# A change to a kernel

A Trainium2 kernel in raw Bass. Each change is traced through the code before it is run; then its result is given, and at the end why.

## The inputs

From the reference program:

~~~python
kernel_name = 'mk_adj_resnorm_d1_adj_r2_e34f85'
_drawn_inputs = setup_inputs
def setup_inputs(seed: int=0):
    np.random.seed(seed)
    _w = jnp.asarray
    def _rec_inputs():
        import jax
        import jax.numpy as jnp
        _gk = jax.random.key(seed)
        x = 7.22e-05 + 1 * jax.random.normal(jax.random.fold_in(_gk, 1), (8, 1024, 256), jnp.float32)
        _a = jax.random.bernoulli(jax.random.fold_in(_gk, 2), 0.00390625, (1024, 1024))
        _a = jnp.logical_or(_a, jnp.swapaxes(_a, -1, -2))
        _a = jnp.logical_or(_a, jnp.eye(1024, dtype=bool))
        _af = _a.astype(jnp.float32)
        _af = _af * jax.random.uniform(jax.random.fold_in(_gk, 3), (1024, 1024), jnp.float32, 0.05, 0.00390622)
        adj = _af
        return (x, adj)
    x, adj = _rec_inputs()
    def _L0_gnn_setup():
        import jax, jax.numpy as jnp
        import numpy as np
        B, N, D, T = (64, 128, 256, 3)
        def _lin(v, W, b):
            return jnp.einsum('...i,oi->...o', v, W) + b
        key = jax.random.key(seed)
        ks = jax.random.split(key, 12)
        s2 = 1.0 / np.sqrt(2 * D)
        s1 = 1.0 / np.sqrt(D)
        return {'x': jax.random.normal(ks[0], (B, N, D), jnp.float32), 'in_mat': jax.random.uniform(ks[1], (N, N), jnp.float32) / N, 'out_mat': jax.random.uniform(ks[2], (N, N), jnp.float32) / N, 'w3_w': jax.random.normal(ks[3], (D, 2 * D), jnp.float32) * s2, 'w3_b': jnp.zeros((D,), jnp.float32), 'u3_w': jax.random.normal(ks[4], (D, D), jnp.float32) * s1, 'u3_b': jnp.zeros((D,), jnp.float32), 'w4_w': jax.random.normal(ks[5], (D, 2 * D), jnp.float32) * s2, 'w4_b': jnp.zeros((D,), jnp.float32), 'w5_w': jax.random.normal(ks[6], (D, 2 * D), jnp.float32) * s2, 'w5_b': jnp.zeros((D,), jnp.float32), 'u5_w': jax.random.normal(ks[7], (D, D), jnp.float32) * s1, 'u5_b': jnp.zeros((D,), jnp.float32)}
    _L0_gnn_all = _L0_gnn_setup()
    _L0_gnn_in = {k: v for k, v in _L0_gnn_all.items() if k in ('w3_w', 'w3_b', 'u3_w', 'u3_b', 'w4_w', 'w4_b', 'w5_w', 'w5_b', 'u5_w', 'u5_b')}
    del _L0_gnn_all
    return {'x': x, 'adj': adj, 'L0_gnn_w3_w': _L0_gnn_in['w3_w'], 'L0_gnn_w3_b': _L0_gnn_in['w3_b'], 'L0_gnn_u3_w': _L0_gnn_in['u3_w'], 'L0_gnn_u3_b': _L0_gnn_in['u3_b'], 'L0_gnn_w4_w': _L0_gnn_in['w4_w'], 'L0_gnn_w4_b': _L0_gnn_in['w4_b'], 'L0_gnn_w5_w': _L0_gnn_in['w5_w'], 'L0_gnn_w5_b': _L0_gnn_in['w5_b'], 'L0_gnn_u5_w': _L0_gnn_in['u5_w'], 'L0_gnn_u5_b': _L0_gnn_in['u5_b']}
def setup_inputs(seed=0):
    import zlib
    import numpy as np
    out = dict(_drawn_inputs(seed))
    spreads = {'L0_gnn_w3_b': (0.0, 0.46),
     'L0_gnn_u3_b': (0.0, 0.407),
     'L0_gnn_w4_b': (0.0, 0.8),
     'L0_gnn_w5_b': (0.0, 0.1),
     'L0_gnn_u5_b': (0.0, 0.1)}
    factors = {'L0_gnn_w3_w': 2.983, 'L0_gnn_w4_w': 7.184}
    for name, (base, spread) in spreads.items():
        noise = np.random.default_rng([zlib.crc32(name.encode()), seed]).standard_normal(out[name].shape)
        drawn = base * np.exp(spread * noise) if base else spread * noise
        out[name] = jnp.asarray(drawn.astype(out[name].dtype))
    for name, factor in factors.items():
        out[name] = (out[name] * factor).astype(out[name].dtype)
    return out
~~~

## The kernel

This version passes the check below. Parts that the changes do not touch are left out, as marked.

~~~python
from contextlib import ExitStack
import concourse.bass as bass
from concourse import mybir
F32 = mybir.dt.float32
F32R = mybir.dt.float32r
ALU = mybir.AluOpType
ACT = mybir.ActivationFunctionType
P = 128
STEPS = 3
EPS = 1e-5
DMA = 16
EXCHANGE = 16 * DMA
FIRST, HOME = 16512, 17920
STREAM, S3, A12, S4 = (0, 0), (0, 1), (1, 0), (1, 1)
TILE = {"B11": 0, "T4": 0, "B21": 1, "T3": 1, "T2": 2, "T1": 3, "B22": 4}
MOVING = ((2, 3), (1, 4))
def gnn_program(nc, x, adj, w3_w, w3_b, u3_w, u3_b, w4_w, w4_b, w5_w, w5_b, u5_w, u5_b, out):
    B, N, D = x.shape
    Q, SQ = 4, 32
    KT = N // P
    DT = D // P
    CH = 512
    CHUNKS = N // CH
    TAIL = CH // P
    KC = KT // 2
    PAIRS = B // 2
    POS = 2 * STEPS
    assert CHUNKS == 2 and DT == 2 and B % 2 == 0 and N % CH == 0
    with ExitStack() as ctx:
        def sb(name, shape, dt=F32):
            return ctx.enter_context(nc.sbuf_tensor(name, shape, dt))
        def sem(name):
            return ctx.enter_context(nc.semaphore(name))
        ident = sb("ident", [P, P])
        bias_in = sb("bias_in", [P, 5, DT])
        bias = sb("bias", [P, 3, DT])
        minus_half = sb("minus_half", [P, KT])
        stats = sb("stats", [P, KT, 6])
        mean2 = sb("mean2", [P, KT])
        minus_mean = sb("minus_mean", [P, KT])
        shift = sb("shift", [P, KT])
        dev = sb("dev", [P, KT])
        sq_dev = sb("sq_dev", [P, KT])
        sum_sq = sb("sum_sq", [P, KT])
        var_eps = sb("var_eps", [P, KT])
        rstd = sb("rstd", [P, KT])
        sigmoid_of = sb("sigmoid_of", [P, KT])
        smalls = 4 * (P + 5 * DT + 3 * DT + 2 * KT + 6 * KT + 8 * KT)
        large_home = sb("large_home", [P, (HOME - FIRST - smalls) // 4])
        adj_ops = sb("adj_ops", [P, 2, 2, KC, CHUNKS, CH], F32R)
        with nc.sbuf_tensor("adjT", [P, KT, CHUNKS, CH], F32) as adjT:
            pass
        adj_sums = sb("adj_sums", [P, KT, CHUNKS, CH], F32R)
        W = ("u3", "w4", "dz", "w5", "u5")
        w_hi = {w: sb(f"{w}T_hi", [P, DT, D], F32R) for w in W}
        w_lo = {w: sb(f"{w}T_lo", [P, DT, D], F32R) for w in W}
        tiles = sb("node_tiles", [P, 5, 2, CH], F32R)
        with nc.sbuf_tensor("weight_rows", [P, 4, 2 * CH], F32) as weight_rows:
            pass
        agg = sb("agg", [P, 2, 2, DT, CH], F32R)
        hT = [sb(f"hT{i}", [P, Q, DT, N // Q]) for i in range(2)]
        rbuf = sb("rbuf", [P, Q, CH])
        h_nodes = sb("h_nodes", [P, Q, DT, KT, SQ])
        x_in = sb("x_in", [P, KT, D])
        x_res = sb("x_res", [P, KT, D])
        held = sb("held", [P, 3, CH])
        saved = [nc.dram_tensor(f"saved_{q}", [P, 2, KC, CH], F32, kind="Internal").ap() for q in ("A11", "A22")]
        slot = [ctx.enter_context(nc.psum_tensor(f"slot{i}", [P, DT, CH], F32)) for i in range(4)]
        X, Z, Y = slot[0][:, 0, :], slot[0][:, 1, :], slot[1][:, 0, :]
        held_1, held_2, held_5 = (held[:, i, :] for i in range(3))
        def halves_of(t):
            return [t.rearrange("p a b -> p (a b)")[:, i * N:(i + 1) * N] for i in range(2)]
        adj_row = halves_of(rbuf[:]) + halves_of(h_nodes[:].rearrange("p i a k d -> p i (a k d)"))
        adj_row += halves_of(x_res[:]) + halves_of(hT[1][:].rearrange("p r a n -> p r (a n)"))
        w_row = {w: weight_rows[:, i, :].rearrange("p (a i) -> p a i", a=DT) for i, w in enumerate(("w3", "w4", "w5"))}
        w_row["dz"] = w_row["w3"]
# ... lines 77 to 89 left out
        s_stored = sem("stored")
        s_end_stored = sem("last_rows_stored")
        s_res_free = sem("x_res_free")
# ... lines 93 to 103 left out
        s_S_hi = sem("adj_sums_hi_ready")
        s_S_lo = sem("adj_sums_lo_ready")
        s_wsum = sem("weight_halves_added")
        s_wdiff = sem("dz_is_w3_minus_w4")
        s_wT = sem("weights_transposed")
        s_w_hi = sem("weights_hi_ready")
        s_w_lo = sem("weights_lo_ready")
        s_bias_in = sem("bias_transposed")
        s_bias = sem("bias_ready")
        s_nat_hi = sem("first_nodes_hi_ready")
        s_nat_lo = sem("first_nodes_lo_ready")
        s_end_V = sem("last_V_done")
        s_end_cand = sem("last_candidate_ready")
        s_end_diff = sem("last_candidate_minus_h")
        s_end_step = sem("last_z_times_difference")
        s_end_h = sem("last_h_updated")
        s_end_T = sem("last_h_transposed")
        s_end_out = sem("last_rows_ready")
        s_A = sem("first_aggregate_done")
        s_P = {m: sem(f"P{m}_done") for m in range(1, 8)}
        s_S = sem("S_done")
        s_R = sem("R_done")
        s_Z = sem("Z_done")
        s_Va = sem("V_of_aggregate_done")
        s_V = sem("V_done")
        s_prep = sem("exchanged")
        s_fin = sem("final_exchanged")
        s_held1 = sem("P1_held")
        s_held2 = sem("U2_held")
        s_held5 = sem("P5_held")
        s_op_hi = {m: sem(f"{m}_hi_ready") for m in TILE}
# ... lines 135 to 138 left out
        s_C22 = sem("C22_whole")
        s_C_hi = [[sem(f"C{c}{a}_hi_ready") for a in range(DT)] for c in range(CHUNKS)]
        s_C_lo = [[sem(f"C{c}{a}_lo_ready") for a in range(DT)] for c in range(CHUNKS)]
        s_h_hi = sem("h_hi_ready")
        s_r = sem("r_ready")
        s_rh_hi = sem("rh_hi_ready")
        s_z = sem("z_ready")
# ... lines 146 to 150 left out
        s_rh_lo = sem("rh_lo_ready")
# ... lines 152 to 155 left out
        s_stat = sem("stats_ready")
# ... lines 157 to 162 left out
        s_shift = sem("shift_ready")
        s_out = sem("out_ready")
        def chunk(i, c):
            return hT[i][:, 2 * c:2 * c + 2, :, :].rearrange("p r a n -> p a r n")
        def like_h(t):
            return t.rearrange("p a (r n) -> p a r n", r=2)
        def gates(c):
            return rbuf[:, 2 * c:2 * c + 2, :]
        def features(t, a):
            return t[:, :, a * P:(a + 1) * P].rearrange("p k (i d) -> p k i d", i=Q)
        def exchanged(a):
            return h_nodes[:, :, a, :, :].rearrange("p i k d -> p k i d")
        def natural(K, a, fresh):
            ks = slice(K * KC, (K + 1) * KC)
            return (features(x_in[:], a) if fresh else exchanged(a))[:, ks]
        def by_feature(t):
            return t.rearrange("p (k i d) -> p k i d", k=KC, i=Q)
        def operand(m, low):
            return by_feature(tiles[:, TILE[m], low, :])
        def moving(c, low):
            return tiles[:, MOVING[c][low], :, :]
        def rh_part(c, low, last):
            return moving(c, low) if last else agg[:, c, low]
        def wide(ps):
            return ps[:].rearrange("p a n -> p (a n)")
        def home(q, low):
            return adj_ops[:, q[0], low, :, q[1], :]
        def whole_home(q):
            return adj_ops[:, q[0], :, :, q[1], :].bitcast(F32)
        def adj_slot(j):
            return slot[j] if j < 4 else slot[2 + j % 2]
        def turned(j, h):
            return wide(adj_slot(j)).rearrange("p (k r q) -> p k r q", r=Q, q=SQ)[:, h * KC:(h + 1) * KC]
        def first_columns(low, j, h):
            return adj_ops[:, h, low].rearrange("p k c (r j q) -> p k (c r) j q", r=2, j=KT)[:, :, :, j]
        def whole_columns(j, h):
            ks = slice(h * KC, (h + 1) * KC)
            return adjT[:, ks].rearrange("p k c (r j q) -> p k (c r) j q", r=2, j=KT)[:, :, :, j]
        def last_h(c, a):
            i = 2 * c + a
            return h_nodes[:].rearrange("p i a k d -> p (i a k d)")[:, i * CH:(i + 1) * CH]
        def nth(g, c):
            return 2 * g + c + 1
        def nth4(g, c, a):
            return 4 * g + 2 * c + a + 1
        def turns(eng, turn):
            turn(0, 0, first=True)
            with eng.Fori(0, PAIRS - 1) as p:
                for pos in range(1, POS):
                    turn(p, pos)
                turn(p + 1, 0)
            for pos in range(1, POS):
                turn(PAIRS - 1, pos, last=True)
        def kind(pos, first, last):
            return (pos == 0 and not first) or pos == POS - 1, pos in (0, POS - 1), not (last and pos == POS - 1)
        block = ctx.enter_context(nc.Block())
        @block.sync
        def _(sp):
            def nat(t, n):
                rows = t[n:n + 1, :, :] if isinstance(n, int) else t[bass.ds(n, 1), :, :]
                return rows.rearrange("b (k p) d -> p (b k) d", p=P)
            def last_rows(t, c, h):
                return t[B - 1, :, :].rearrange("(t h c n) d -> h c n t d", t=TAIL, h=2, c=CHUNKS)[h][c]
            def last_tiles(c, h):
                return x_in[h * P // 2:(h + 1) * P // 2, c * TAIL:(c + 1) * TAIL, :]
            def load_adj(j):
                sp.dma_start(adj_row[j], adj[j * P:(j + 1) * P, :]).then_inc(s_adj[j], DMA)
            def load_x_in(n):
                sp.dma_start(x_in[:], nat(x, n)).then_inc(s_xin, DMA)
            def load_x_res(n):
                sp.dma_start(x_res[:], nat(x, n)).then_inc(s_xres, DMA)
            def exchange_to_nodes(done, n, moved):
                for c in range(CHUNKS):
                    sp.wait_ge(done, nth(n, c))
                    for r in (2 * c, 2 * c + 1):
                        for i in range(Q):
                            sp.dma_start(h_nodes[r * SQ:(r + 1) * SQ, i, :, :, :].rearrange("p a k d -> p (a k d)"),
                                         rbuf[i * SQ:(i + 1) * SQ, r, :]).then_inc(moved, DMA)
            def exchange_to_features(i_h, blocks, n):
                for half_ in range(2):
                    sp.wait_ge(s_blocks, nth(n, half_))
                    for i in (2 * half_, 2 * half_ + 1):
                        for r in range(Q):
                            sp.dma_start(hT[i_h][i * SQ:(i + 1) * SQ, r, :, :].rearrange("p a n -> p (a n)"),
                                         blocks[r * SQ:(r + 1) * SQ, i, :]).then_inc(s_prep, DMA)
            for j in range(KC):
                load_adj(j)
            x_0 = nat(x, 0)
            sp.dma_start(x_in[:, 0:KC, :], x_0[:, 0:KC, :]).then_inc(s_x_half, DMA)
            sp.dma_start(x_in[:, KC:KT, :], x_0[:, KC:KT, :]).then_inc(s_xin, DMA)
            for j in range(KC, KT):
                load_adj(j)
# ... lines 255 to 262 left out
            def turn(p, pos, first=False, last=False):
# ... lines 264 to 271 left out
                if last and pos == 1:
                    sp.wait_ge(s_op_lo["B22"], g)
                    for c in range(CHUNKS):
                        for h in range(2):
                            sp.dma_start(last_tiles(c, h), last_rows(x, c, h)).then_inc(s_xin, DMA)
                if not prepare:
                    sp.wait_ge(s_res_free, n + 1)
                    load_x_res(n)
                if final:
# ... lines 281 to 284 left out
                    exchange_to_nodes(s_blocks, g + 1, s_prep)
                if final and prepare:
                    sp.wait_ge(s_prep, EXCHANGE * (g + 2))
                    load_x_res(n)
                if prepare and not first:
                    sp.wait_ge(s_P[4], g)
                    sp.dma_start(whole_home(STREAM), saved[0]).then_inc(s_A11, DMA)
                if pos == 1 and not last:
                    sp.wait_ge(s_op_lo["B22"], g)
                    load_x_in(2 * p + 2)
                if pos == POS - 1 and not last:
                    sp.wait_ge(s_op_lo["B22"], g + 1)
                    load_x_in(2 * p + 3)
            turns(sp, turn)
            for c in range(CHUNKS):
                sp.wait_ge(s_out, B + c)
                if c == 1:
                    sp.wait_ge(s_end_out, 1)
                for h in range(2):
                    sp.dma_start(last_rows(out, c, h), last_tiles(c, h)).then_inc(s_end_stored, DMA)
            sp.wait_ge(s_end_stored, DMA * 2 * CHUNKS)
            sp.wait_ge(s_stored, DMA * (B - 1))
        @block.gpsimd
        def _(pool):
            nc.gpsimd.memset(ident[:], 0.0).then_inc(s_ident0, 1)
            nc.gpsimd.memset(minus_half[:], -0.5).then_inc(s_half, 1)
            pool.wait_ge(s_ident0, 1)
            nc.gpsimd.affine_select(out=ident[:], in_=ident[:], compare_op=ALU.not_equal, fill=1.0, base=0,
                                    pattern=[[-1, P]], channel_multiplier=1).then_inc(s_ident, 1)
            for i, b in enumerate((w3_b, u3_b, w4_b, w5_b, u5_b)):
                pool.dma_start(bias_row[i * DT:(i + 1) * DT, :], b.rearrange("(a p) -> a p", p=P)).then_inc(s_b, DMA)
            nc.gpsimd.memset(large_home[:], 0.0).then_inc(s_res_free, 1)
            pool.wait_ge(s_half, 1)
            def rows(m, ks):
                pool.wait_ge(s_var, m + 1)
                nc.gpsimd.tensor_tensor(rstd[:, ks], var_eps[:, ks], minus_half[:, ks], ALU.pow).then_inc(s_rstd, 1)
                pool.wait_ge(s_mean, m + 1)
                pool.wait_ge(s_rstd, m + 1)
                nc.gpsimd.tensor_tensor(shift[:, ks], minus_mean[:, ks], rstd[:, ks], ALU.mult).then_inc(s_shift, 1)
            def normalise_and_store(n):
                rows(n, slice(0, KT))
                pool.wait_ge(s_shift, n + 1)
                for k in range(KT):
                    row = nc.gpsimd.tensor_scalar(x_res[:, k, :], x_res[:, k, :], rstd[:, k:k + 1], shift[:, k:k + 1],
                                                  ALU.mult, ALU.add)
                row.then_inc(s_out, 1)
                pool.wait_ge(s_out, n + 1)
                pool.dma_start(out[n, :, :].rearrange("(k p) d -> p k d", p=P), x_res[:]).then_inc(s_stored, DMA)
                pool.wait_ge(s_stored, DMA * (n + 1))
                nc.gpsimd.memset(large_home[:], 0.0).then_inc(s_res_free, 1)
            for n in range(B - 1):
                normalise_and_store(n)
            for c in range(CHUNKS):
                rows(B - 1 + c, slice(c * TAIL, (c + 1) * TAIL))
        @block.tensor
        def _(pe):
            def product(ps, stationary, moving_, opens=True, closes=True, continues=False, outs=range(DT)):
                for a in outs:
                    todo = [(s, m) for k, (m_hi, m_lo) in enumerate(moving_)
                            for s, m in ((stationary(0, k, a), m_hi), (stationary(1, k, a), m_hi),
                                         (stationary(0, k, a), m_lo))]
                    for n, (s, m) in enumerate(todo):
                        last = nc.tensor.matmul(ps[:, a, :], s, m, start=opens and n == 0,
                                                stop=closes and n == len(todo) - 1, skip_group_check=continues)
                return last
            def block_product(ps, m, hi, lo, adds=False):
                node = tiles[:, TILE[m]]
                for k in range(KC):
                    cols = slice(k * P, (k + 1) * P)
                    for n, (low, mov) in enumerate(((0, hi), (1, hi), (0, lo))):
                        last = nc.tensor.matmul(ps, node[:, low, cols], mov[:, k, :], start=not adds and k == n == 0,
                                                stop=k == KC - 1 and n == 2, skip_group_check=adds)
                return last
            def weight(w):
                return lambda low, k, a: (w_hi[w], w_lo[w])[low][:, k, a * P:(a + 1) * P]
            def halves(hi, lo):
                return [(hi[:, k, :], lo[:, k, :]) for k in range(DT)]
            def aggregate(c):
                return halves(agg[:, c, 0], agg[:, c, 1])
            def half_A(c, h, ks=range(KT)):
                def cols(t):
                    return t.rearrange("p (r h n) -> p h r n", r=2, h=2)[:, h]
# ... lines 367 to 375 left out
            def wake_clock(n):
                for _ in range(n):
                    nc.tensor.transpose(slot[0][:, 0, 0:P], ident[:], ident[:])
            def adj_turn(j):
                pe.wait_ge(s_adj[j], DMA)
                if j >= 4:
                    pe.wait_ge(s_adj_lo, 2 * (j - 1 if j >= 6 else 4))
                    pe.wait_ge(s_adj_f, 2 * (j - 2 if j >= 6 else j - 3))
                for k in range(KT):
                    turned_ = nc.tensor.transpose(wide(adj_slot(j))[:, k * P:(k + 1) * P],
                                                  adj_row[j][:, k * P:(k + 1) * P], ident[:])
                    if k % KC == KC - 1:
                        turned_.then_inc(s_adjT, 1)
            def weight_turn(s, ws):
                for i, w in enumerate(ws):
                    for it in range(DT):
                        for ot in range(DT):
                            last = nc.tensor.transpose(slot[s][:, i, it * D + ot * P:it * D + (ot + 1) * P],
                                                       w_row[w][:, ot, it * P:(it + 1) * P], ident[:])
                last.then_inc(s_wT, 1)
# ... lines 396 to 401 left out
            def weights_first():
                pe.wait_ge(s_adj_f, 2 * (KT - 1))
                pe.wait_ge(s_w, 5 * DMA)
                pe.wait_ge(s_wsum, 3)
                weight_turn(2, ("u3", "w4"))
                pe.wait_ge(s_wdiff, 1)
                weight_turn(3, ("dz", "w5"))
            def weights_last():
                pe.wait_ge(s_w_lo, 1)
                pe.wait_ge(s_b, 5 * DMA)
                nc.tensor.transpose(slot[2][:, 1, 0:5 * DT], bias_row, ident[0:5 * DT, 0:5 * DT])
                weight_turn(2, ("u5",))
# ... lines 414 to 429 left out
            def turn(p, pos, first=False, last=False):
                g = POS * p + pos
                prepare = kind(pos, first, last)[2]
                def block_products():
                    pe.wait_ge(s_cand, nth4(g - 1, 0, 0))
                    pe.wait_ge(s_A11, DMA * g)
                    pe.wait_ge(s_op_lo["B11"], g)
                    block_product(X, "B11", home(STREAM, 0), home(STREAM, 1)).then_inc(s_P[1], 1)
                    pe.wait_ge(s_cand, nth4(g - 1, 0, 1))
                    pe.wait_ge(s_op_lo["B21"], g)
                    block_product(Z, "B21", home(A12, 0), home(A12, 1)).then_inc(s_P[2], 1)
# ... lines 441 to 443 left out
                    block_product(X, "T2", S2_hi, S2_lo, adds=True).then_inc(s_P[6], 1)
                    pe.wait_ge(s_cand, nth4(g - 1, 1, 0))
                    pe.wait_ge(s_op_lo["T1"], g)
                    block_product(Y, "T1", S1_hi, S1_lo).then_inc(s_P[5], 1)
# ... lines 448 to 457 left out
                def do_first_R(c):
                    pe.wait_ge(s_w_lo, 3)
                    pe.wait_ge(s_bias_in, 1)
                    pe.wait_ge(s_C_lo[c][0], 1)
                    pe.wait_ge(s_C_lo[c][1], 1)
                    product(slot[2 + c], weight("w4"), aggregate(c), closes=False)
                    pe.wait_ge(s_h_lo, nth(g, c))
                    product(slot[2 + c], weight("u3"), halves(moving(c, 0), moving(c, 1)), opens=False
                            ).then_inc(s_R, 1)
                def do_R(c):
                    pe.wait_ge(s_h_lo, nth(g, c))
                    pe.wait_ge(s_step, nth(g - 1, c))
                    product(slot[2 + c], weight("u3"), halves(moving(c, 0), moving(c, 1)), closes=False
                            ).then_inc(s_S, 1)
                    pe.wait_ge(s_C_lo[c][0], g + 1)
                    pe.wait_ge(s_C_lo[c][1], g + 1)
                    product(slot[2 + c], weight("w4"), aggregate(c), opens=False).then_inc(s_R, 1)
                def do_Z(c):
                    pe.wait_ge(s_r, nth(g, c))
                    product(slot[2 + c], weight("dz"), aggregate(c), opens=False, continues=True).then_inc(s_Z, 1)
                def V_from_aggregate(c):
                    product(slot[c], weight("w5"), aggregate(c), closes=False).then_inc(s_Va, 1)
                def V_from_h(c):
                    ps = slot[c]
                    for k in range(DT):
                        pe.wait_ge(s_rh_lo, nth4(g, c, k))
                        for a in range(DT):
                            for n, (s, low) in enumerate(((w_hi, 0), (w_lo, 0), (w_hi, 1))):
                                last_ = nc.tensor.matmul(ps[:, a, :], s["u5"][:, k, a * P:(a + 1) * P],
                                                         agg[:, c, low, k, :], start=False,
                                                         stop=k == DT - 1 and n == 2)
                    last_.then_inc(s_V, 1)
                def last_V_from_h(c):
                    pe.wait_ge(s_rh_lo, nth4(g, c, 1))
                    for a in range(DT):
                        product(slot[c], weight("u5"), halves(moving(c, 0), moving(c, 1)), opens=False, outs=(a,)
                                ).then_inc(s_end_V, 1)
# ... lines 495 to 518 left out
            def last_h_to_nodes(c, ps):
                for a in range(DT):
                    pe.wait_ge(s_end_h, nth(c, a))
                    for t in range(TAIL):
                        turned_ = nc.tensor.transpose(wide(ps)[:, t * D + a * P:t * D + (a + 1) * P],
                                                      last_h(c, a)[:, t * P:(t + 1) * P], ident[:])
                        if a == DT - 1 and t % 2:
                            turned_.then_inc(s_end_T, 1)
            turns(pe, turn)
        @block.scalar
        def _(act):
            def copy(dst, src):
                return nc.scalar.activation(dst, src, ACT.Copy)
            def normalise(m, t, rows):
                act.wait_ge(s_shift, m + 1)
                for k in rows:
                    row = nc.scalar.activation(t[:, k, :], t[:, k, :], ACT.Identity, scale=rstd[:, k:k + 1],
                                               bias=shift[:, k:k + 1])
                row.then_inc(s_out, 1)
            def adj_hi(j):
                for h in range(2):
                    act.wait_ge(s_adjT, 2 * j + h + 1)
                    copy(first_columns(0, j, h), turned(j, h)).then_inc(s_adj_hi, 1)
            def adj_whole(j):
                for h in range(2):
                    act.wait_ge(s_adj_lo, 2 * j + h + 1)
                    copy(whole_columns(j, h), turned(j, h)).then_inc(s_adj_f, 1)
            def first_nodes_hi(K, loaded):
                act.wait_ge(loaded, DMA)
                copy(tiles[:, 2 * K:2 * K + 2, 0, :].rearrange("p a (k f) -> p k a f", k=KC),
                     x_in[:, K * KC:(K + 1) * KC, :].rearrange("p k (a f) -> p k a f", a=DT)).then_inc(s_nat_hi, 1)
            def weight_hi(s, n, ws):
                act.wait_ge(s_wT, n)
                for k, w in enumerate(ws):
                    last = copy(w_hi[w][:].rearrange("p a o -> p (a o)"), slot[s][:, k, :])
                last.then_inc(s_w_hi, 1)
# ... lines 555 to 570 left out
            def turn(p, pos, first=False, last=False):
# ... lines 572 to 575 left out
                def C_hi(c, a, src):
                    copy(agg[:, c, 0, a, :], src).then_inc(s_C_hi[c][a], 1)
                def h_hi(c):
                    copy(like_h(moving(c, 0)), chunk(i, c)).then_inc(s_h_hi, 1)
                def r(c):
                    act.wait_ge(s_R, nth(g, c))
# ... lines 582 to 587 left out
                    for a in range(DT):
                        gate = nc.scalar.activation(gates(c)[:, a, :], slot[2 + c][:, a, :], ACT.Sigmoid,
                                                    bias=bias[:, 1, a:a + 1])
                    gate.then_inc(s_r, 1)
                def z(c):
                    act.wait_ge(s_Z, nth(g, c))
                    for a in range(DT):
                        gate = nc.scalar.activation(slot[2 + c][:, a, :], slot[2 + c][:, a, :], ACT.Sigmoid,
                                                    bias=bias[:, 0, a:a + 1])
                    gate.then_inc(s_z, 1)
                def rh_hi(c):
                    act.wait_ge(s_rh, nth(g, c))
                    if prepare:
                        act.wait_ge(s_Va, nth(g, c))
                    else:
                        act.wait_ge(s_S, nth(g - 1, c))
                    for k in range(DT):
                        copy(rh_part(c, 0, not prepare)[:, k, :], gates(c)[:, k, :]).then_inc(s_rh_hi, 1)
                def candidate(c, a):
                    return nc.scalar.activation(gates(c)[:, a, :], slot[c][:, a, :], ACT.Tanh, bias=bias[:, 2, a:a + 1])
                def last_candidate(c):
                    for a in range(DT):
                        act.wait_ge(s_end_V, nth(c, a))
                        candidate(c, a).then_inc(s_end_cand, 1)
                def tile_of_S_free(c):
                    if first:
                        act.wait_ge(s_R, nth(g, c))
                    else:
                        act.wait_ge(s_S, nth(g - 1, c))
                def B11_hi():
                    if first:
                        act.wait_ge(s_A, 2)
                    else:
                        act.wait_ge(s_P[4], g)
                    if fresh:
                        act.wait_ge(s_xin, DMA * (2 * p + (2 if pos == 0 else 3)))
                    else:
                        act.wait_ge(s_prep, EXCHANGE * (g + 2))
                    copy(operand("B11", 0), natural(0, 0, fresh)).then_inc(s_op_hi["B11"], 1)
                def T1_T2_hi():
                    tile_of_S_free(0)
                    act.wait_ge(s_T["T1"], g + 1)
                    copy(tiles[:, TILE["T1"], 0, :], held_1).then_inc(s_op_hi["T1"], 1)
                    act.wait_ge(s_T["T2"], g + 1)
                    copy(tiles[:, TILE["T2"], 0, :], held_2).then_inc(s_op_hi["T2"], 1)
                def B21_B22_hi():
                    tile_of_S_free(1)
                    copy(operand("B21", 0), natural(1, 0, fresh)).then_inc(s_op_hi["B21"], 1)
                    copy(operand("B22", 0), natural(1, 1, fresh)).then_inc(s_op_hi["B22"], 1)
# ... lines 637 to 652 left out
                def S4_S1_hi():
                    act.wait_ge(s_A22, DMA)
                    act.wait_ge(s_S_f, 4)
                    copy(home(S4, 0), S4_f).then_inc(s_S_hi, 1)
                    act.wait_ge(s_S_lo, 1)
                    copy(S1_hi, S1_f).then_inc(s_S_hi, 1)
                def S2_hi_():
                    act.wait_ge(s_S_lo, 2)
                    copy(S2_hi, S2_f).then_inc(s_S_hi, 1)
# ... lines 662 to 716 left out
                if prepare:
                    z(1)
                    rh_hi(1)
                    for c in range(CHUNKS):
                        act.wait_ge(s_V, nth(g, c))
                        for a in range(DT):
                            candidate(c, a).then_inc(s_cand, 1)
                else:
                    rh_hi(0)
                    r(1)
                    rh_hi(1)
                    z(0)
                    last_candidate(0)
                    z(1)
                    last_candidate(1)
            turns(act, turn)
            normalise(B - 1, x_in, range(TAIL))
            normalise(B, x_in, range(TAIL, TAIL + TAIL // 2))
        @block.vector
        def _(dve):
            def lo(dst, src, hi):
                return nc.vector.tensor_tensor(dst, src, hi.bitcast(F32), ALU.subtract)
            def add(dst, one, other):
                return nc.vector.tensor_tensor(dst, one, other, ALU.add)
            def sub(dst, one, other):
                return nc.vector.tensor_tensor(dst, one, other, ALU.subtract)
            def adj_lo(j):
                for h in range(2):
                    dve.wait_ge(s_adj_hi, 2 * j + h + 1)
                    lo(first_columns(1, j, h), turned(j, h), first_columns(0, j, h)).then_inc(s_adj_lo, 1)
            def by_blocks(t):
                return t.rearrange("p (b d) -> p b d", d=SQ)
            def blocks_of_x(half_, blocks):
                x_v = x_in[:].rearrange("p k (a i d) -> p i a k d", a=DT, i=Q)
                out_v = blocks.rearrange("p i (a k q) -> p i a k q", a=DT, k=KT)
                for i in (2 * half_, 2 * half_ + 1):
                    t = nc.vector.transpose(out_v[:, i], x_v[:, i])
                t.then_inc(s_blocks, 1)
            def blocks_of_h(i, c, g, done):
                dve.wait_ge(s_h, nth(g, c))
                nc.vector.transpose(by_blocks(gates(c).rearrange("p r n -> p (r n)")),
                                    by_blocks(hT[i][:, 2 * c:2 * c + 2, :, :].rearrange("p r a n -> p (r a n)"))
                                    ).then_inc(done, 1)
            def first_nodes_lo(K):
                dve.wait_ge(s_nat_hi, K + 1)
                at = [tiles[:, 2 * K:2 * K + 2, low, :].rearrange("p a (k f) -> p k a f", k=KC) for low in range(2)]
                lo(at[1], x_in[:, K * KC:(K + 1) * KC, :].rearrange("p k (a f) -> p k a f", a=DT), at[0]
                   ).then_inc(s_nat_lo, 1)
            def row0_whole():
                for h in range(2):
                    add(whole_columns(0, h), first_columns(0, 0, h).bitcast(F32), first_columns(1, 0, h).bitcast(F32)
                        ).then_inc(s_row0_f, 1)
# ... lines 769 to 779 left out
            for w in ("w3", "w4", "w5"):
                add(w_row[w][:, :, 0:D], w_row[w][:, :, 0:D], w_row[w][:, :, D:2 * D]).then_inc(s_wsum, 1)
            dve.wait_ge(s_wsum, 3)
            sub(w_row["dz"][:, :, 0:D], w_row["w3"][:, :, 0:D], w_row["w4"][:, :, 0:D]).then_inc(s_wdiff, 1)
            def weight_lo(s, n, ws):
                dve.wait_ge(s_w_hi, n)
                for k, w in enumerate(ws):
                    last = lo(w_lo[w][:].rearrange("p a o -> p (a o)"), slot[s][:, k, :],
                              w_hi[w][:].rearrange("p a o -> p (a o)"))
                last.then_inc(s_w_lo, 1)
            dve.wait_ge(s_adj_f, 2 * (KT - 1))
            dve.wait_ge(s_row0_f, 2)
            add(S1_f, A21_f, A22_f).then_inc(s_S_f, 1)
            weight_lo(2, 1, ("u3", "w4"))
            weight_lo(3, 2, ("dz", "w5"))
            dve.wait_ge(s_S_f, 1)
            sub(S3_f, A11_f, A21_f).then_inc(s_S_f, 1)
            def update(g, i, c):
                h, cand = chunk(i, c), like_h(gates(c))
                dve.wait_ge(s_cand, nth4(g, c, 1))
                sub(cand, cand, h).then_inc(s_diff, 1)
                dve.wait_ge(s_z, nth(g, c))
                dve.wait_ge(s_diff, nth(g, c))
                nc.vector.tensor_tensor(gates(c), gates(c), slot[2 + c][:], ALU.mult).then_inc(s_step, 1)
                dve.wait_ge(s_step, nth(g, c))
                add(h, h, cand).then_inc(s_h, 1)
            def update_last(c):
                i = 1
                for a in range(DT):
                    h = hT[i][:, 2 * c:2 * c + 2, a, :].rearrange("p r (k q) -> p r k q", k=KT)
                    cand = gates(c)[:, a, :]
                    dve.wait_ge(s_end_cand, nth(c, a))
                    sub(cand, cand, hT[i][:, 2 * c:2 * c + 2, a, :]).then_inc(s_end_diff, 1)
                    dve.wait_ge(s_z, nth(POS * PAIRS - 1, c))
                    dve.wait_ge(s_end_diff, nth(c, a))
                    nc.vector.tensor_tensor(cand, cand, slot[2 + c][:, a, :], ALU.mult).then_inc(s_end_step, 1)
                    dve.wait_ge(s_end_step, nth(c, a))
                    add(last_h(c, a).rearrange("p (k r q) -> p r k q", k=KT, r=2), h,
                        cand.rearrange("p (r k q) -> p r k q", k=KT, r=2)).then_inc(s_end_h, 1)
            def last_residual(c):
                ps = slot[2 - 2 * c]
                for h in range(2):
                    rows = x_in[:, c * TAIL + 2 * h:c * TAIL + 2 * h + 2, :].rearrange("p k d -> p (k d)")
                    dve.wait_ge(s_end_T, nth(c, h))
                    add(rows, rows, ps[:, h, :]).then_inc(s_res, 1)
                dve.wait_ge(s_res, DT * (B - 1) + nth(c, 1))
            def residual(n):
                dve.wait_ge(s_xres, DMA * (n + 1))
                dve.wait_ge(s_fin, EXCHANGE * (n + 1))
                for a in range(DT):
                    add(features(x_res, a), features(x_res, a), exchanged(a)).then_inc(s_res, 1)
            def statistics(t, rows):
                for k in rows:
                    nc.vector.bn_stats(stats[:, k, :], t[:, k, :]).then_inc(s_stat, 1)
            def variances(m, rows, stats_before):
                ks = slice(rows[0], rows[-1] + 1)
                dve.wait_ge(s_stat, stats_before + len(rows))
                add(mean2[:, ks], stats[:, ks, 1], stats[:, ks, 4]).then_inc(s_halves, 1)
                sub(dev[:, ks], stats[:, ks, 1], stats[:, ks, 4]).then_inc(s_halves, 1)
                add(sum_sq[:, ks], stats[:, ks, 2], stats[:, ks, 5]).then_inc(s_halves, 1)
                dve.wait_ge(s_halves, 3 * m + 3)
                nc.vector.tensor_scalar(minus_mean[:, ks], mean2[:, ks], -0.5, None, ALU.mult).then_inc(s_mean, 1)
                nc.vector.scalar_tensor_tensor(sq_dev[:, ks], dev[:, ks], 0.25, dev[:, ks], ALU.mult,
                                               ALU.mult).then_inc(s_sq, 1)
                dve.wait_ge(s_sq, m + 1)
                nc.vector.scalar_tensor_tensor(var_eps[:, ks], sum_sq[:, ks], 1.0 / D, sq_dev[:, ks], ALU.mult,
                                               ALU.add).then_inc(s_var0, 1)
                dve.wait_ge(s_var0, m + 1)
                nc.vector.tensor_scalar(var_eps[:, ks], var_eps[:, ks], EPS, None, ALU.add).then_inc(s_var, 1)
            def turn(p, pos, first=False, last=False):
                g = POS * p + pos
# ... lines 851 to 853 left out
                def C_lo(c, a, src):
                    dve.wait_ge(s_C_hi[c][a], g + 1)
                    lo(agg[:, c, 1, a, :], src, agg[:, c, 0, a, :]).then_inc(s_C_lo[c][a], 1)
                def h_lo(c):
                    dve.wait_ge(s_h_hi, nth(g, c))
                    lo(like_h(moving(c, 1)), chunk(i, c), like_h(moving(c, 0))).then_inc(s_h_lo, 1)
                def late_lo(m, whole):
                    dve.wait_ge(s_op_hi[m], g)
                    lo(tiles[:, TILE[m], 1, :], whole, tiles[:, TILE[m], 0, :]).then_inc(s_op_lo[m], 1)
                def blocks_of_next_x():
                    dve.wait_ge(s_xin, DMA * (2 * p + (2 if pos == 0 else 3)))
                    if not first:
                        dve.wait_ge(s_res_free, n + 1)
                    blocks = x_res[:].rearrange("p (i k) d -> p i (k d)", i=Q)
                    blocks_of_x(0, blocks)
                    blocks_of_x(1, blocks)
                def first_half():
# ... lines 871 to 874 left out
                    for k, (a, b) in enumerate(((0, 1), (2, 1), (3, 4))):
                        add(bias[:, k, :], bias_in[:, a, :], bias_in[:, b, :]).then_inc(s_bias, 1)
                    dve.wait_ge(s_S_f, 2)
                    sub(S2_f, S1_f, A11_f).then_inc(s_S_f, 1)
                    dve.wait_ge(s_S_f, 3)
                    sub(S4_f, A12_f, S2_f).then_inc(s_S_f, 1)
                    h_lo(0)
                    C_lo(1, 0, slot[1][:, 0, :])
# ... lines 883 to 886 left out
                def S4_lo():
                    dve.wait_ge(s_S_hi, 2)
                    lo(home(S4, 1), S4_f, home(S4, 0)).then_inc(s_S_lo, 1)
                def S1_lo_():
                    dve.wait_ge(s_S_hi, 3)
                    lo(S1_lo, S1_f, S1_hi).then_inc(s_S_lo, 1)
                def S2_lo_():
                    dve.wait_ge(s_S_hi, 4)
                    lo(S2_lo, S2_f, S2_hi).then_inc(s_S_lo, 1)
                def half():
# ... lines 897 to 902 left out
                    dve.wait_ge(s_held1, g)
                    add(Z, Z, held_1).then_inc(s_C11, 1)
                    late_lo("T4", held_5)
                    C_lo(0, 0, Z)
# ... lines 907 to 909 left out
                    dve.wait_ge(s_held5, g)
                    add(held_5, X, held_5).then_inc(s_C22, 1)
                    if fresh and prepare:
                        blocks_of_next_x()
                    dve.wait_ge(s_P[3], g)
                    dve.wait_ge(s_held2, g)
                    add(Y, held_2, Y).then_inc(s_C12, 1)
                    h_lo(1)
                    C_lo(1, 1, held_5)
                    C_lo(0, 1, Y)
                    C_lo(1, 0, X)
                def sums_of_nodes():
                    if fresh:
                        dve.wait_ge(s_xin, DMA * (2 * p + (2 if pos == 0 else 3)))
                    else:
                        dve.wait_ge(s_prep, EXCHANGE * (g + 2))
                    sub(by_feature(held_1), natural(0, 1, fresh), natural(0, 0, fresh)).then_inc(s_T["T1"], 1)
                    dve.wait_ge(s_T["T1"], g + 1)
                    sub(by_feature(held_2), natural(1, 1, fresh), by_feature(held_1)).then_inc(s_T["T2"], 1)
                    dve.wait_ge(s_T["T2"], g + 1)
                    sub(by_feature(held_5), natural(1, 0, fresh), by_feature(held_2)).then_inc(s_T["T4"], 1)
                def node_operand_lo(m, whole):
                    dve.wait_ge(s_op_hi[m], g + 1)
                    lo(operand(m, 1), whole, operand(m, 0)).then_inc(s_op_lo[m], 1)
                def early_lo():
                    node_operand_lo("B11", natural(0, 0, fresh))
                    node_operand_lo("T1", by_feature(held_1))
                    node_operand_lo("T2", by_feature(held_2))
                def T3_sum():
                    dve.wait_ge(s_op_lo["T2"], g + 1)
                    sub(by_feature(held_2), natural(1, 1, fresh), natural(0, 1, fresh)).then_inc(s_T["T3"], 1)
                def late_node_lo():
                    T3_sum()
                    node_operand_lo("B21", natural(1, 0, fresh))
                    node_operand_lo("B22", natural(1, 1, fresh))
                def rh(c):
                    dve.wait_ge(s_r, nth(g, c))
                    nc.vector.tensor_tensor(like_h(gates(c)), like_h(gates(c)), chunk(i, c), ALU.mult).then_inc(s_rh, 1)
                def rh_lo(c):
                    for k in range(DT):
                        dve.wait_ge(s_rh_hi, nth4(g, c, k))
                        lo(rh_part(c, 1, not prepare)[:, k, :], gates(c)[:, k, :], rh_part(c, 0, not prepare)[:, k, :]
                           ).then_inc(s_rh_lo, 1)
                if first:
                    first_half()
# ... lines 955 to 972 left out
                if prepare:
# ... lines 974 to 981 left out
                    if final:
                        dve.wait_ge(s_res, nth(n, 1))
                        statistics(x_res, range(KT))
                    rh_lo(1)
                    if final:
                        variances(n, range(KT), KT * n)
                    update(g, i, 0)
                else:
                    residual(n)
                    rh(0)
                    dve.wait_ge(s_res, nth(n, 1))
                    rh_lo(0)
                    statistics(x_res, range(KT))
                    rh(1)
                    rh_lo(1)
                    variances(n, range(KT), KT * n)
            turns(dve, turn)
            update_last(0)
            dve.wait_ge(s_xin, DMA * (B + 2 * CHUNKS))
            last_residual(0)
            statistics(x_in, range(TAIL))
            update_last(1)
            dve.wait_ge(s_shift, B - 1)
            variances(B - 1, range(TAIL), KT * (B - 1))
            last_residual(1)
            statistics(x_in, range(TAIL, KT))
            variances(B, range(TAIL, KT), KT * (B - 1) + TAIL)
            dve.wait_ge(s_shift, B + 1)
            for k in range(TAIL + TAIL // 2, KT):
                row = nc.vector.tensor_scalar(x_in[:, k, :], x_in[:, k, :], rstd[:, k:k + 1], shift[:, k:k + 1],
                                              ALU.mult, ALU.add)
            row.then_inc(s_end_out, 1)
_INS = ["x", "adj"] + [f"L0_gnn_{n}" for n in ("w3_w", "w3_b", "u3_w", "u3_b", "w4_w", "w4_b", "w5_w", "w5_b", "u5_w", "u5_b")]
def kernel(**inputs):
    import numpy as _np
    import concourse.bacc as _bacc
    from concourse.bass_utils import run_bass_kernel_spmd as _run
    nc = _bacc.Bacc("TRN2", target_bir_lowering=False, num_devices=1)
    arrays, args = {}, []
    for name in _INS:
        a = _np.ascontiguousarray(inputs[name])
        arrays[f"in_{name}_dram"] = a
        args.append(nc.dram_tensor(f"in_{name}_dram", a.shape, mybir.dt.from_np(a.dtype), kind="ExternalInput").ap())
    args.append(nc.dram_tensor("out_dram", inputs["x"].shape, F32, kind="ExternalOutput").ap())
    gnn_program(nc, *args)
    return _run(nc, [arrays], core_ids=[0]).results[0]["out_dram"]
~~~

## The check

Each version is built for the chip and then run in the instruction-level simulator with its race detector on. The run must end, and the outputs must be finite and agree with the reference within bounds. A version can fail by a data race, a semaphore race, a deadlock, NaN or inf, wrong values, a read of memory that it has not written, or a refusal by the build. The simulator fills memory that was never written with NaN and refuses most reads of bytes that still belong to an earlier tile. The race detector takes semaphore waits and drains, with what follows from them, as order. Queue order serves between TensorE's matmuls and transposes, except in the row-tile case below; on another engine it does not order a compute instruction's write after an earlier compute instruction's read, whatever the distance. It also counts as data races, when nothing orders them, two engines on one PSUM bank and 32-partition quadrant, reads included; two matmuls from different row tiles of one tiling mode into one bank and quadrant; and two Pool instructions in which different Q7 cores both read or both write the same 16 partitions, the cores being counted from each operand's start partition. A wait on an engine's compute instruction covers its earlier compute instructions. Most reads of SBUF or PSUM bytes last written under another tensor's name are refused, padding included.

## Change 1, to the kernel above

~~~diff
--- before.py
+++ after.py
@@ -45,7 +45,8 @@
         var_eps = sb("var_eps", [P, KT])
         rstd = sb("rstd", [P, KT])
         sigmoid_of = sb("sigmoid_of", [P, KT])
-        smalls = 4 * (P + 5 * DT + 3 * DT + 2 * KT + 6 * KT + 8 * KT)
+        moments = sb("moments", [P, TAIL, 2])
+        smalls = 4 * (P + 5 * DT + 3 * DT + 2 * KT + 6 * KT + 8 * KT + 2 * TAIL)
         large_home = sb("large_home", [P, (HOME - FIRST - smalls) // 4])
         adj_ops = sb("adj_ops", [P, 2, 2, KC, CHUNKS, CH], F32R)
         with nc.sbuf_tensor("adjT", [P, KT, CHUNKS, CH], F32) as adjT:
@@ -116,6 +117,10 @@
         s_end_cand = sem("last_candidate_ready")
         s_end_diff = sem("last_candidate_minus_h")
         s_end_step = sem("last_z_times_difference")
+        s_end_zh = sem("last_z_times_h")
+        s_end_kept = sem("last_h_minus_z_times_h")
+        s_end_var = sem("last_moments_ready")
+        s_end_rstd = sem("last_rstd_ready")
         s_end_h = sem("last_h_updated")
         s_end_T = sem("last_h_transposed")
         s_end_out = sem("last_rows_ready")
@@ -201,6 +206,10 @@
         def last_h(c, a):
             i = 2 * c + a
             return h_nodes[:].rearrange("p i a k d -> p (i a k d)")[:, i * CH:(i + 1) * CH]
+        def last_rows(t, c, h):
+            return t[B - 1, :, :].rearrange("(t h c n) d -> h c n t d", t=TAIL, h=2, c=CHUNKS)[h][c]
+        def last_tiles(c, h):
+            return x_in[h * P // 2:(h + 1) * P // 2, c * TAIL:(c + 1) * TAIL, :]
         def nth(g, c):
             return 2 * g + c + 1
         def nth4(g, c, a):
@@ -221,10 +230,6 @@
             def nat(t, n):
                 rows = t[n:n + 1, :, :] if isinstance(n, int) else t[bass.ds(n, 1), :, :]
                 return rows.rearrange("b (k p) d -> p (b k) d", p=P)
-            def last_rows(t, c, h):
-                return t[B - 1, :, :].rearrange("(t h c n) d -> h c n t d", t=TAIL, h=2, c=CHUNKS)[h][c]
-            def last_tiles(c, h):
-                return x_in[h * P // 2:(h + 1) * P // 2, c * TAIL:(c + 1) * TAIL, :]
             def load_adj(j):
                 sp.dma_start(adj_row[j], adj[j * P:(j + 1) * P, :]).then_inc(s_adj[j], DMA)
             def load_x_in(n):
@@ -297,10 +302,10 @@
                     load_x_in(2 * p + 3)
             turns(sp, turn)
             for c in range(CHUNKS):
-                sp.wait_ge(s_out, B + c)
+                sp.wait_ge(s_out, B)
                 if c == 1:
                     sp.wait_ge(s_end_out, 1)
-                for h in range(2):
+                for h in range(2 - c):
                     sp.dma_start(last_rows(out, c, h), last_tiles(c, h)).then_inc(s_end_stored, DMA)
             sp.wait_ge(s_end_stored, DMA * 2 * CHUNKS)
             sp.wait_ge(s_stored, DMA * (B - 1))
@@ -330,12 +335,17 @@
                 row.then_inc(s_out, 1)
                 pool.wait_ge(s_out, n + 1)
                 pool.dma_start(out[n, :, :].rearrange("(k p) d -> p k d", p=P), x_res[:]).then_inc(s_stored, DMA)
-                pool.wait_ge(s_stored, DMA * (n + 1))
-                nc.gpsimd.memset(large_home[:], 0.0).then_inc(s_res_free, 1)
+                if n < B - 2:
+                    pool.wait_ge(s_stored, DMA * (n + 1))
+                    nc.gpsimd.memset(large_home[:], 0.0).then_inc(s_res_free, 1)
             for n in range(B - 1):
                 normalise_and_store(n)
-            for c in range(CHUNKS):
-                rows(B - 1 + c, slice(c * TAIL, (c + 1) * TAIL))
+            rows(B - 1, slice(0, TAIL))
+            for h in range(2):
+                ks = slice(2 * h, 2 * h + 2)
+                pool.wait_ge(s_end_var, 2 * h + 2)
+                nc.gpsimd.tensor_scalar(rstd[:, TAIL + 2 * h:TAIL + 2 * h + 2], moments[:, ks, 1], EPS, -0.5, ALU.add,
+                                        ALU.pow).then_inc(s_end_rstd, 1)
         @block.tensor
         def _(pe):
             def product(ps, stationary, moving_, opens=True, closes=True, continues=False, outs=range(DT)):
@@ -608,6 +618,8 @@
                 def last_candidate(c):
                     for a in range(DT):
                         act.wait_ge(s_end_V, nth(c, a))
+                        if c == 1:
+                            act.wait_ge(s_end_kept, 1)
                         candidate(c, a).then_inc(s_end_cand, 1)
                 def tile_of_S_free(c):
                     if first:
@@ -731,7 +743,8 @@
                     last_candidate(1)
             turns(act, turn)
             normalise(B - 1, x_in, range(TAIL))
-            normalise(B, x_in, range(TAIL, TAIL + TAIL // 2))
+            act.wait_ge(s_end_out, 1)
+            act.dma_start(last_rows(out, 1, 1), last_tiles(1, 1)).then_inc(s_end_stored, DMA)
         @block.vector
         def _(dve):
             def lo(dst, src, hi):
@@ -803,15 +816,23 @@
                 nc.vector.tensor_tensor(gates(c), gates(c), slot[2 + c][:], ALU.mult).then_inc(s_step, 1)
                 dve.wait_ge(s_step, nth(g, c))
                 add(h, h, cand).then_inc(s_h, 1)
+            def last_kept():
+                h = chunk(1, 1)
+                dve.wait_ge(s_z, nth(POS * PAIRS - 1, 1))
+                dve.wait_ge(s_rh_lo, nth4(POS * PAIRS - 1, 1, 1))
+                nc.vector.tensor_tensor(like_h(gates(1)), like_h(slot[3][:]), h, ALU.mult).then_inc(s_end_zh, 1)
+                dve.wait_ge(s_end_zh, 1)
+                sub(h, h, like_h(gates(1))).then_inc(s_end_kept, 1)
             def update_last(c):
                 i = 1
                 for a in range(DT):
                     h = hT[i][:, 2 * c:2 * c + 2, a, :].rearrange("p r (k q) -> p r k q", k=KT)
                     cand = gates(c)[:, a, :]
                     dve.wait_ge(s_end_cand, nth(c, a))
-                    sub(cand, cand, hT[i][:, 2 * c:2 * c + 2, a, :]).then_inc(s_end_diff, 1)
-                    dve.wait_ge(s_z, nth(POS * PAIRS - 1, c))
-                    dve.wait_ge(s_end_diff, nth(c, a))
+                    if c == 0:
+                        sub(cand, cand, hT[i][:, 2 * c:2 * c + 2, a, :]).then_inc(s_end_diff, 1)
+                        dve.wait_ge(s_z, nth(POS * PAIRS - 1, c))
+                        dve.wait_ge(s_end_diff, nth(c, a))
                     nc.vector.tensor_tensor(cand, cand, slot[2 + c][:, a, :], ALU.mult).then_inc(s_end_step, 1)
                     dve.wait_ge(s_end_step, nth(c, a))
                     add(last_h(c, a).rearrange("p (k r q) -> p r k q", k=KT, r=2), h,
@@ -997,19 +1018,26 @@
                     variances(n, range(KT), KT * n)
             turns(dve, turn)
             update_last(0)
+            last_kept()
             dve.wait_ge(s_xin, DMA * (B + 2 * CHUNKS))
             last_residual(0)
             statistics(x_in, range(TAIL))
-            update_last(1)
             dve.wait_ge(s_shift, B - 1)
             variances(B - 1, range(TAIL), KT * (B - 1))
+            update_last(1)
             last_residual(1)
-            statistics(x_in, range(TAIL, KT))
-            variances(B, range(TAIL, KT), KT * (B - 1) + TAIL)
-            dve.wait_ge(s_shift, B + 1)
-            for k in range(TAIL + TAIL // 2, KT):
-                row = nc.vector.tensor_scalar(x_in[:, k, :], x_in[:, k, :], rstd[:, k:k + 1], shift[:, k:k + 1],
-                                              ALU.mult, ALU.add)
+            for h in range(2):
+                ks = range(TAIL + 2 * h, TAIL + 2 * h + 2)
+                statistics(x_in, ks)
+                for k in ks:
+                    dve.wait_ge(s_stat, KT * (B - 1) + k + 1)
+                    nc.vector.bn_aggr(moments[:, k - TAIL, :], stats[:, k, :]).then_inc(s_end_var, 1)
+            for h in range(2):
+                dve.wait_ge(s_end_var, 2 * h + 2)
+                dve.wait_ge(s_end_rstd, h + 1)
+                for k in range(2 * h, 2 * h + 2):
+                    row = nc.vector.tensor_scalar(x_in[:, TAIL + k, :], x_in[:, TAIL + k, :], moments[:, k, 0:1],
+                                                  rstd[:, TAIL + k:TAIL + k + 1], ALU.subtract, ALU.mult)
             row.then_inc(s_end_out, 1)
 _INS = ["x", "adj"] + [f"L0_gnn_{n}" for n in ("w3_w", "w3_b", "u3_w", "u3_b", "w4_w", "w4_b", "w5_w", "w5_b", "u5_w", "u5_b")]
 def kernel(**inputs):
~~~

### Trace

1. Hunks in order.
- `moments` [P,4,2] is added (32 bytes per partition), and `smalls` grows by `2 * TAIL` words.
- Four semaphores are added: `s_end_zh`, `s_end_kept`, `s_end_var`, `s_end_rstd`.
- `last_rows` and `last_tiles` move to the outer scope.
- SP waits `s_out` B for both chunks and stores three quarters of the last batch.
- Pool skips the store wait and memset for n=B-2, runs one `rows`, then two `tensor_scalar` with pow.
- ACT waits `s_end_kept` in `last_candidate(1)`, drops `normalise(B, ...)` and issues one store.
- DVE gains `last_kept`, shortens `update_last(1)`, reorders the tail, and uses `bn_aggr`, `moments` and `rstd[:, 4:8]`.

2. Space. Before, `smalls` = 4*(128+10+6+16+48+64) = 1088, and `large_home` holds (1408-1088)/4 = 80 words. Now `smalls` = 1120 and `large_home` holds 72 words. The home of `adj_ops` stays at 17920 if 32-byte pieces pack. Sum: 17920 + 65536 (adj_ops) + 32768 + 20480 (weights) + 20480 (tiles) + 16384 (agg) + 16384 (hT) + 8192 (rbuf) + 8192 (h_nodes) + 8192 + 8192 (x_in, x_res) + 6144 (held) = 228864. The limit is about 229,300, so about 450 bytes remain. Even a 64-byte rounding would fit. `adjT` and `weight_rows` are placed relative to their neighbours, so they alias as before.

3. `s_res_free` loses its eighth increment. Increments are 1 at the start plus n=0..5, total 7. SP in the last turn does `sp.wait_ge(s_res_free, n + 1)` for the batch that `load_x_res(n)` loads, the seventh one (n=6): 7. `blocks_of_next_x` runs only where a new x is prepared, which is earlier. The line defining n is left out; the seven-batch loop of Pool fixes n=6 as the largest `x_res` batch. No one needs 8.

4. Can Pool overwrite something still being read after the dropped `s_stored` wait? Its next writes are `rstd[:, 0:4]` and `shift[:, 0:4]`. Their readers are the Pool rows of n=6, and `pool.wait_ge(s_out, n + 1)` at 7 covers them. The store in flight reads `x_res`, which nobody writes again. SP still waits `s_stored` for DMA*7 at the end.

5. `s_out`: Pool gives 7; ACT `normalise(B - 1, ...)` gives the eighth after `s_shift` 8, which Pool produces after its wait on 7. So 7 cannot be met by ACT's increment. SP waits 8 and no longer 9. The wait matches the one remaining ACT normalise.

6. Store counts: SP issues c=0 h=0,1 and c=1 h=0; ACT issues c=1 h=1. That is 4 increments of 16 = 64, the wait being `DMA * 2 * CHUNKS` = 64. Two queues share the semaphore, but only the total of all is waited for. The Trainium skill's DMA page warns that shared semaphores mislead on intermediate counts; here every DMA must land for 64. A plain copy from ACT is HWDGE and allowed. Both late stores wait `s_end_out`, on the last DVE row, which covers the earlier DVE rows.

7. `last_kept`, first write: gates(1) = slot[3] * h. Who still reads gates(1)? ACT `rh_hi(1)` and DVE `rh_lo(1)`. The wait is `nth4(23, 1, 1)` = 92+2+1+1 = 96, the last of 24*4 increments, and `rh_lo(1)` waited `s_rh_hi` 96. Both readers are finished. z(1) is in slot[3] after `s_z` = 48. Shapes: `like_h` of [P,2,512] is [P,2,2,256], equal to `chunk(1, 1)`. One PSUM input only, with two SBUF operands starting at partition 0.

8. Does PE or ACT touch slot[3]'s banks meanwhile? ACT finished z(1) with its `s_z` increment, and PE's Z product precedes it through `s_Z`. The candidates read slot[0] and slot[1]. `last_residual` takes slot[2] and slot[0], the targets of the end transposes, and `wake_clock` writes slot[0]. The call sites between lines 495 and 518 are left out and not guessed at; no printed line puts PE in slot[3] after the last Z.

9. Second write: h = h - z*h in place after `s_end_zh` 1. Other DVE reads of that chunk (`h_lo`, `rh`) are earlier and covered by this wait. ACT's `h_hi(1)` is covered by the `s_h_hi` wait in `h_lo(1)`. Exchanges into hT precede the turn's use of it. PE reads only `moving` and `agg`.

10. Candidate 1: ACT writes gates(1) after `s_end_kept` 1, so DVE's read of z*h is finished. Cycle? ACT's order is z(0), last_candidate(0), z(1), last_candidate(1). DVE's is update_last(0), last_kept. `last_kept` needs z(1), which needs only PE's Z and ACT's earlier work; update_last(0) needs candidate 0. No printed wait closes a loop.

11. update_last(1): DVE waits `s_end_cand` 3 and 4. It reads kept h without its own `s_end_kept` wait; is the same-engine read ordered? ACT raised `s_end_cand` 3 only after `s_end_kept` 1, so the order follows transitively. `s_end_step` counts 3, 4 stay right. `s_end_diff` now ends at 2, and its printed waits are only c=0. Algebra: (h - z*h) + z*cand equals h + z*(cand - h). The `last_h` target in `h_nodes` was read by `residual(6)`, covered by the `s_res` wait.

12. Moved `variances(7)`: `s_stat` stands at 56+4 = 60, as waited. `s_shift` 7 comes from Pool's rows(6), whose `s_var` 7 DVE gave earlier. `s_halves` waits 24. last_residual(0) and (1) wait `s_res` 16 and 18.

13. Statistics of chunk 1: h=0 writes stats rows 4, 5, counts 61, 62; the waits are 56+4+1 = 61 and 62. h=1 gives 63, 64. Earlier reads of stats rows 4..7, by variances(6), were covered by `s_halves` 21. `bn_aggr` takes [P,6] to [P,2]; the hand formula (sum_sq/D + dev²/4) is the aggregate of the same two groups, so mean and population variance agree.

14. Pool reads `moments[:, 0:2, 1]` (words 1, 3) after `s_end_var` 2, while DVE writes words 4..7: disjoint. At h=1 it waits 4. Output `rstd[:, 4:6]` then `[:, 6:8]`; ACT reads only `rstd[:, 0:4]`. All operands are SBUF, start at partition 0, and add then pow gives (var+eps)^-0.5. Pow is already used on Pool.

15. Final rows: waits `s_end_var` 2/4 and `s_end_rstd` 1/2; subtract mean, multiply rstd, both scalars fp32. In-place writes to x_in rows 4..7 follow `bn_stats` reads covered by `s_stat` 64. ACT no longer writes rows 4 and 5, and DVE now covers 4..7. Rows 0..3 are ACT's.

16. Weighing. Riskiest is the in-place reuse of gates(1) and hT chunk 1, ordered by the `s_rh_lo` 96 wait, `s_end_zh`, and `act.wait_ge(s_end_kept, 1)`. Residual doubt lies in left-out PE call sites and the form of `bn_aggr`. No printed line leads to a failure; the forecast is that it passes.

Verdict before the run: it passes the check (chance of passing: 86 in 100).

### Result

The version was refused by the build.

~~~text
AssertionError: tensor_scalar on nc.gpsimd: op0=add and op1=pow must each be one of bypass, add, subtract, mult, max, min, is_equal, is_gt, is_ge, is_le, is_lt, the Pool engine's TENSOR_SCALAR op set (neuron-cc: NCC_IXCG966 "Instruction engine check failed (Pool)"; a bit-vector op pair is a Vector-engine-only form there, NCC_IBIR766). not_equal and the bit-vector ops run on nc.vector.tensor_scalar; divide, pow, mod and abs_max on neither engine's tensor_scalar
  line 1054, in kernel: gnn_program(nc, *args)
  line 312, in gnn_program: @block.gpsimd
  line 347, in _: nc.gpsimd.tensor_scalar(rstd[:, TAIL + 2 * h:TAIL + 2 * h + 2], moments[:, ks, 1], EPS, -0.5, ALU.add,
~~~

## Trying a fix

The build refuses the new Pool instruction `nc.gpsimd.tensor_scalar(rstd[:, TAIL + 2 * h:TAIL + 2 * h + 2], moments[:, ks, 1], EPS, -0.5, ALU.add,` because its op1 is pow, which that engine's TENSOR_SCALAR does not have. Step 14 passed it with "Pow is already used on Pool", but the power in `rows` is a `tensor_tensor` with the tile `minus_half`. The other printed Pool `tensor_scalar` uses mult and add, both in the listed set. The message says that `nc.vector.tensor_scalar` has no pow either, so moving the line to DVE would not help. A repair can add EPS first and then raise by `tensor_tensor`, with a wait between the two, since queue order does not order that read after the write. `var_eps[:, TAIL:]` is free by then, and DVE's stream stays as the change arranged it.

~~~diff
--- before.py
+++ after.py
@@ -121,4 +121,5 @@
         s_end_kept = sem("last_h_minus_z_times_h")
         s_end_var = sem("last_moments_ready")
+        s_end_eps = sem("last_var_eps_ready")
         s_end_rstd = sem("last_rstd_ready")
         s_end_h = sem("last_h_updated")
@@ -345,6 +346,9 @@
                 ks = slice(2 * h, 2 * h + 2)
                 pool.wait_ge(s_end_var, 2 * h + 2)
-                nc.gpsimd.tensor_scalar(rstd[:, TAIL + 2 * h:TAIL + 2 * h + 2], moments[:, ks, 1], EPS, -0.5, ALU.add,
-                                        ALU.pow).then_inc(s_end_rstd, 1)
+                cols = slice(TAIL + 2 * h, TAIL + 2 * h + 2)
+                nc.gpsimd.tensor_scalar(var_eps[:, cols], moments[:, ks, 1], EPS, None, ALU.add).then_inc(s_end_eps, 1)
+                pool.wait_ge(s_end_eps, h + 1)
+                nc.gpsimd.tensor_tensor(rstd[:, cols], var_eps[:, cols], minus_half[:, cols], ALU.pow
+                                        ).then_inc(s_end_rstd, 1)
         @block.tensor
         def _(pe):
~~~

Add is in the listed set, and the power takes the form that `rows` already builds. `variances(7)` writes only `var_eps[:, 0:4]`, and earlier uses of columns 4 to 7 are covered by `s_var` 7 and `s_rstd` 7. `s_end_rstd` still counts to 2. No SBUF is added, only one semaphore. The remaining risk is a fault the refusal hid, such as the form of `bn_aggr` or a left-out PE line; a pass is likelier than not. Chance of passing: 83 in 100.

The patched version passed the check.

The pass confirms that `ALU.add` alone builds in Pool's `tensor_scalar`, and that `tensor_tensor` with `minus_half` raises `var_eps` correctly; the patched version was not run on a chip. The patch cures the fault for the check. By the check's rules the wait on `s_end_eps` is needed, since the power reads what the addition wrote. Only doing the addition and the power in one Pool instruction is given up. No run tested that wait alone.

## Why change 1 failed

An ALU operation is legal per instruction and per engine: Pool's `tensor_tensor` takes `pow`, while `tensor_scalar` takes it on neither Pool nor DVE. The message reports a refusal at build time, whatever the semaphore order. Before the change the chunk went through `variances`, where DVE added `EPS`, and through `rows`, where Pool raised the sum to `minus_half`; both forms build.

On a chip. The build refuses this version, so no program exists and nothing reaches a chip.

The trace in hindsight. Step 14 reached the right instruction and checked memories, start partitions and counts, and then closed legality with "Pow is already used on Pool." It assumed that an ALU operation accepted in `tensor_tensor` is also accepted in `tensor_scalar` on the same engine.

The printed kernel gave a warning. It spends a whole buffer, `minus_half = sb("minus_half", [P, KT])`, a Pool memset to -0.5 and the wait on `s_half` to hand a constant exponent to `tensor_tensor`. An immediate -0.5 would spare Pool that operand and its wait if `pow` were legal in Pool's `tensor_scalar`. That does not prove the rule, but it should have kept the question open and the confidence lower.

Step 16 left its doubt with the PE call sites and the form of `bn_aggr`, and the patched version passes with both as the change left them. Its sentence "No printed line leads to a failure" is false: the Pool `tensor_scalar` with `ALU.pow` is printed in the diff. The counts of steps 3, 5, 6 and 13 hold on a recount, and the space sum of step 2 holds up to the rounding of small pieces.

To carry over. When a change moves an ALU operation to another kind of instruction or to another engine, check it against the set for that instruction on that engine: `pow` is accepted in Pool's `tensor_tensor` here and refused in `tensor_scalar`. A constant buffer that feeds an exponent is a reason to look.
